# Attention tail of the second layer reworked: value products and output projections done for two query tiles at a time, with the projection result moved into the rotating shared PSUM banks

A Trainium2 kernel in raw Bass, reviewed for correctness before it was run.

## The reference

~~~python
import numpy as np
import jax
import jax.numpy as jnp
def _softmax(x, axis=-1):
    return jax.nn.softmax(x, axis=axis)
def _gelu(x):
    return jax.nn.gelu(x, approximate=True)
def _silu(x):
    return jax.nn.silu(x)
def _sigmoid(x):
    return jax.nn.sigmoid(x)
def _layernorm(x, axis=-1, eps=1e-05):
    m = jnp.mean(x, axis=axis, keepdims=True)
    v = jnp.var(x, axis=axis, keepdims=True)
    return (x - m) / jnp.sqrt(v + eps)
def _scatter_add(tgt, idx, src, axis=0):
    return tgt.at[idx].add(src)
def _segment_sum(src, seg, n):
    return jax.ops.segment_sum(src, seg, n)
kernel_name = 'mk_sandwich_d1_jaxref_r8_199340'
def setup_inputs(seed: int=0):
    np.random.seed(seed)
    _w = jnp.asarray
    def _L0_attn_setup():
        import jax, jax.numpy as jnp
        import numpy as np
        H = 16
        CHUNK = 64
        EPS = 1e-05
        def _forward(x, wq, wk, wv, wo, fq1_w, fq1_b, fq2_w, fq2_b, fk1_w, fk1_b, fk2_w, fk2_b, norm_w):
            B, L, D = x.shape
            dk = D // H
            def proj(w):
                return (x @ w.T).reshape(B, L, H, dk).transpose(0, 2, 1, 3)
            q, k, v = (proj(wq), proj(wk), proj(wv))
            q = (q @ fq1_w.T + fq1_b) * (q @ fq2_w.T + fq2_b)
            k = (k @ fk1_w.T + fk1_b) * (k @ fk2_w.T + fk2_b)
            scale = dk ** (-0.5)
            n = L // CHUNK
            qc = q.reshape(B, H, n, CHUNK, dk) * scale
            kc = k.reshape(B, H, n, CHUNK, dk)
            vc = v.reshape(B, H, n, CHUNK, dk)
            kv = jnp.einsum('bhncd,bhnce->bhnde', kc, vc)
            kv = jnp.cumsum(kv, axis=2)
            kv = jnp.concatenate([jnp.zeros_like(kv[:, :, :1]), kv[:, :, :-1]], axis=2)
            inter = jnp.einsum('bhncd,bhnde->bhnce', qc, kv)
            s = jnp.einsum('bhncd,bhnmd->bhncm', qc, kc)
            mask = jnp.tril(jnp.ones((CHUNK, CHUNK), bool))
            s = jnp.where(mask, s, 0.0)
            intra = jnp.einsum('bhncm,bhnmd->bhncd', s, vc)
            o = (inter + intra).reshape(B, H, L, dk)
            o = o * jax.lax.rsqrt(jnp.mean(o * o, axis=-1, keepdims=True) + EPS) * norm_w
            o = o.transpose(0, 2, 1, 3).reshape(B, L, D)
            return o @ wo.T
        key = jax.random.key(seed)
        ks = jax.random.split(key, 16)
        B, L, D = (2, 512, 256)
        dk = D // H
        g = 2 ** (-2.5)
        def xav(k, n):
            lim = g * np.sqrt(6.0 / (2 * n))
            return jax.random.uniform(k, (n, n), jnp.float32, -lim, lim)
        return {'x': jax.random.normal(ks[0], (B, L, D), jnp.float32), 'wq': xav(ks[1], D), 'wk': xav(ks[2], D), 'wv': xav(ks[3], D), 'wo': xav(ks[4], D), 'fq1_w': xav(ks[5], dk), 'fq1_b': jnp.zeros((dk,), jnp.float32), 'fq2_w': xav(ks[6], dk), 'fq2_b': jnp.zeros((dk,), jnp.float32), 'fk1_w': xav(ks[7], dk), 'fk1_b': jnp.zeros((dk,), jnp.float32), 'fk2_w': xav(ks[8], dk), 'fk2_b': jnp.zeros((dk,), jnp.float32), 'norm_w': jnp.ones((dk,), jnp.float32)}
    _L0_attn_in = _L0_attn_setup()
    def _L0_ffn_setup():
        import jax, jax.numpy as jnp
        import numpy as np
        B, S, H = (1, 128, 256)
        NH, NKV, D = (32, 8, 64)
        GROUPS = NH // NKV
        E, F, TOPK = (8, 1024, 2)
        EPS = 1e-05
        def rmsnorm(x, w):
            return x * jax.lax.rsqrt(jnp.mean(x * x, axis=-1, keepdims=True) + EPS) * w
        def attention(h, wq, wk, wv, wo):
            b, s, _ = h.shape
            q = (h @ wq).reshape(b, s, NH, D).transpose(0, 2, 1, 3)
            k = (h @ wk).reshape(b, s, NKV, D).transpose(0, 2, 1, 3)
            v = (h @ wv).reshape(b, s, NKV, D).transpose(0, 2, 1, 3)
            k = jnp.repeat(k, GROUPS, axis=1)
            v = jnp.repeat(v, GROUPS, axis=1)
            scores = jnp.einsum('bhqd,bhkd->bhqk', q, k) / jnp.sqrt(jnp.float32(D))
            causal = jnp.tril(jnp.ones((s, s), bool))
            scores = jnp.where(causal, scores, jnp.finfo(scores.dtype).min)
            attn = jax.nn.softmax(scores, axis=-1)
            out = jnp.einsum('bhqk,bhkd->bhqd', attn, v)
            out = out.transpose(0, 2, 1, 3).reshape(b, s, NH * D)
            return out @ wo
        def moe(h, gate_w, w1, w2, w3):
            b, s, hd = h.shape
            t = h.reshape(-1, hd)
            T = t.shape[0]
            probs = jax.nn.softmax(t @ gate_w, axis=-1)
            topw, topi = jax.lax.top_k(probs, TOPK)
            topw = topw / jnp.sum(topw, axis=-1, keepdims=True)
            combine = jnp.zeros((T, E), t.dtype).at[jnp.arange(T)[:, None], topi].add(topw)
            up = jnp.einsum('th,ehf->etf', t, w1)
            gated = jax.nn.relu(up) * jnp.einsum('th,ehf->etf', t, w3)
            down = jnp.einsum('etf,efh->eth', gated, w2)
            out = jnp.einsum('eth,te->th', down, combine)
            return out.reshape(b, s, hd)
        key = jax.random.key(seed)
        ks = jax.random.split(key, 12)
        sc = 0.02
        return {'x': jax.random.normal(ks[0], (B, S, H), dtype=jnp.float32), 'ln1_w': jnp.ones((H,), jnp.float32), 'wq': jax.random.normal(ks[1], (H, NH * D), jnp.float32) * sc, 'wk': jax.random.normal(ks[2], (H, NKV * D), jnp.float32) * sc, 'wv': jax.random.normal(ks[3], (H, NKV * D), jnp.float32) * sc, 'wo': jax.random.normal(ks[4], (NH * D, H), jnp.float32) * sc, 'ln2_w': jnp.ones((H,), jnp.float32), 'gate_w': jax.random.normal(ks[5], (H, E), jnp.float32) * sc, 'w1': jax.random.normal(ks[6], (E, H, F), jnp.float32) * sc, 'w2': jax.random.normal(ks[7], (E, F, H), jnp.float32) * sc, 'w3': jax.random.normal(ks[8], (E, H, F), jnp.float32) * sc}
    _L0_ffn_in = _L0_ffn_setup()
    _d = {'L0_attn_x': _L0_attn_in['x'], 'L0_attn_wq': _L0_attn_in['wq'], 'L0_attn_wk': _L0_attn_in['wk'], 'L0_attn_wv': _L0_attn_in['wv'], 'L0_attn_wo': _L0_attn_in['wo'], 'L0_attn_fq1_w': _L0_attn_in['fq1_w'], 'L0_attn_fq1_b': _L0_attn_in['fq1_b'], 'L0_attn_fq2_w': _L0_attn_in['fq2_w'], 'L0_attn_fq2_b': _L0_attn_in['fq2_b'], 'L0_attn_fk1_w': _L0_attn_in['fk1_w'], 'L0_attn_fk1_b': _L0_attn_in['fk1_b'], 'L0_attn_fk2_w': _L0_attn_in['fk2_w'], 'L0_attn_fk2_b': _L0_attn_in['fk2_b'], 'L0_attn_norm_w': _L0_attn_in['norm_w'], 'L0_ffn_ln1_w': _L0_ffn_in['ln1_w'], 'L0_ffn_wq': _L0_ffn_in['wq'], 'L0_ffn_wk': _L0_ffn_in['wk'], 'L0_ffn_wv': _L0_ffn_in['wv'], 'L0_ffn_wo': _L0_ffn_in['wo'], 'L0_ffn_ln2_w': _L0_ffn_in['ln2_w'], 'L0_ffn_gate_w': _L0_ffn_in['gate_w'], 'L0_ffn_w1': _L0_ffn_in['w1'], 'L0_ffn_w2': _L0_ffn_in['w2'], 'L0_ffn_w3': _L0_ffn_in['w3']}
    _x0 = _d['L0_attn_x']
    _d['L0_attn_x'] = jax.random.normal(jax.random.fold_in(jax.random.key(seed), 1), (2, 1024, 256), dtype=_x0.dtype)
    del _x0
    return _d
def reference(L0_attn_x, L0_attn_wq, L0_attn_wk, L0_attn_wv, L0_attn_wo, L0_attn_fq1_w, L0_attn_fq1_b, L0_attn_fq2_w, L0_attn_fq2_b, L0_attn_fk1_w, L0_attn_fk1_b, L0_attn_fk2_w, L0_attn_fk2_b, L0_attn_norm_w, L0_ffn_ln1_w, L0_ffn_wq, L0_ffn_wk, L0_ffn_wv, L0_ffn_wo, L0_ffn_ln2_w, L0_ffn_gate_w, L0_ffn_w1, L0_ffn_w2, L0_ffn_w3):
    def _L0_attn_ref(x, wq, wk, wv, wo, fq1_w, fq1_b, fq2_w, fq2_b, fk1_w, fk1_b, fk2_w, fk2_b, norm_w):
        import jax, jax.numpy as jnp
        import numpy as np
        H = 16
        CHUNK = 64
        EPS = 1e-05
        def _forward(x, wq, wk, wv, wo, fq1_w, fq1_b, fq2_w, fq2_b, fk1_w, fk1_b, fk2_w, fk2_b, norm_w):
            B, L, D = x.shape
            dk = D // H
            def proj(w):
                return (x @ w.T).reshape(B, L, H, dk).transpose(0, 2, 1, 3)
            q, k, v = (proj(wq), proj(wk), proj(wv))
            q = (q @ fq1_w.T + fq1_b) * (q @ fq2_w.T + fq2_b)
            k = (k @ fk1_w.T + fk1_b) * (k @ fk2_w.T + fk2_b)
            scale = dk ** (-0.5)
            n = L // CHUNK
            qc = q.reshape(B, H, n, CHUNK, dk) * scale
            kc = k.reshape(B, H, n, CHUNK, dk)
            vc = v.reshape(B, H, n, CHUNK, dk)
            kv = jnp.einsum('bhncd,bhnce->bhnde', kc, vc)
            kv = jnp.cumsum(kv, axis=2)
            kv = jnp.concatenate([jnp.zeros_like(kv[:, :, :1]), kv[:, :, :-1]], axis=2)
            inter = jnp.einsum('bhncd,bhnde->bhnce', qc, kv)
            s = jnp.einsum('bhncd,bhnmd->bhncm', qc, kc)
            mask = jnp.tril(jnp.ones((CHUNK, CHUNK), bool))
            s = jnp.where(mask, s, 0.0)
            intra = jnp.einsum('bhncm,bhnmd->bhncd', s, vc)
            o = (inter + intra).reshape(B, H, L, dk)
            o = o * jax.lax.rsqrt(jnp.mean(o * o, axis=-1, keepdims=True) + EPS) * norm_w
            o = o.transpose(0, 2, 1, 3).reshape(B, L, D)
            return o @ wo.T
        return _forward(x, wq, wk, wv, wo, fq1_w, fq1_b, fq2_w, fq2_b, fk1_w, fk1_b, fk2_w, fk2_b, norm_w)
    def _L0_ffn_ref(x, ln1_w, wq, wk, wv, wo, ln2_w, gate_w, w1, w2, w3):
        import jax, jax.numpy as jnp
        import numpy as np
        B, S, H = (1, 128, 256)
        NH, NKV, D = (32, 8, 64)
        GROUPS = NH // NKV
        E, F, TOPK = (8, 1024, 2)
        EPS = 1e-05
        def rmsnorm(x, w):
            return x * jax.lax.rsqrt(jnp.mean(x * x, axis=-1, keepdims=True) + EPS) * w
        def attention(h, wq, wk, wv, wo):
            b, s, _ = h.shape
            q = (h @ wq).reshape(b, s, NH, D).transpose(0, 2, 1, 3)
            k = (h @ wk).reshape(b, s, NKV, D).transpose(0, 2, 1, 3)
            v = (h @ wv).reshape(b, s, NKV, D).transpose(0, 2, 1, 3)
            k = jnp.repeat(k, GROUPS, axis=1)
            v = jnp.repeat(v, GROUPS, axis=1)
            scores = jnp.einsum('bhqd,bhkd->bhqk', q, k) / jnp.sqrt(jnp.float32(D))
            causal = jnp.tril(jnp.ones((s, s), bool))
            scores = jnp.where(causal, scores, jnp.finfo(scores.dtype).min)
            attn = jax.nn.softmax(scores, axis=-1)
            out = jnp.einsum('bhqk,bhkd->bhqd', attn, v)
            out = out.transpose(0, 2, 1, 3).reshape(b, s, NH * D)
            return out @ wo
        def moe(h, gate_w, w1, w2, w3):
            b, s, hd = h.shape
            t = h.reshape(-1, hd)
            T = t.shape[0]
            probs = jax.nn.softmax(t @ gate_w, axis=-1)
            topw, topi = jax.lax.top_k(probs, TOPK)
            topw = topw / jnp.sum(topw, axis=-1, keepdims=True)
            combine = jnp.zeros((T, E), t.dtype).at[jnp.arange(T)[:, None], topi].add(topw)
            up = jnp.einsum('th,ehf->etf', t, w1)
            gated = jax.nn.relu(up) * jnp.einsum('th,ehf->etf', t, w3)
            down = jnp.einsum('etf,efh->eth', gated, w2)
            out = jnp.einsum('eth,te->th', down, combine)
            return out.reshape(b, s, hd)
        h = x + attention(rmsnorm(x, ln1_w), wq, wk, wv, wo)
        return h + moe(rmsnorm(h, ln2_w), gate_w, w1, w2, w3)
    x = L0_attn_x
    x = x + _layernorm(_L0_attn_ref(_layernorm(x, axis=-1), L0_attn_wq, L0_attn_wk, L0_attn_wv, L0_attn_wo, L0_attn_fq1_w, L0_attn_fq1_b, L0_attn_fq2_w, L0_attn_fq2_b, L0_attn_fk1_w, L0_attn_fk1_b, L0_attn_fk2_w, L0_attn_fk2_b, L0_attn_norm_w), axis=-1)
    x = x + _layernorm(_L0_ffn_ref(_layernorm(x, axis=-1), L0_ffn_ln1_w, L0_ffn_wq, L0_ffn_wk, L0_ffn_wv, L0_ffn_wo, L0_ffn_ln2_w, L0_ffn_gate_w, L0_ffn_w1, L0_ffn_w2, L0_ffn_w3), axis=-1)
    return x
_drawn_inputs = setup_inputs
def setup_inputs(seed=0):
    import zlib
    import numpy as np
    out = dict(_drawn_inputs(seed))
    spreads = {'L0_attn_fq1_b': (0.0, 0.1),
     'L0_attn_fq2_b': (0.0, 0.1),
     'L0_attn_fk1_b': (0.0, 0.1),
     'L0_attn_fk2_b': (0.0, 0.1),
     'L0_attn_norm_w': (1.0, 0.2),
     'L0_ffn_ln1_w': (1.0, 0.6),
     'L0_ffn_ln2_w': (1.0, 0.6)}
    factors = {'L0_ffn_wq': 8.0,
     'L0_ffn_wk': 8.0,
     'L0_ffn_gate_w': 4.102,
     'L0_ffn_w1': 4.45,
     'L0_ffn_w2': 3.707,
     'L0_ffn_w3': 3.686}
    for name, (base, spread) in spreads.items():
        noise = np.random.default_rng([zlib.crc32(name.encode()), seed]).standard_normal(out[name].shape)
        drawn = base * np.exp(spread * noise) if base else spread * noise
        out[name] = jnp.asarray(drawn.astype(out[name].dtype))
    for name, factor in factors.items():
        out[name] = (out[name] * factor).astype(out[name].dtype)
    return out
~~~

## The kernel before

This version passed the check below.

Parts that the change does not touch are left out, as marked.

~~~python
from contextlib import ExitStack
import concourse.bass as bass
from concourse import mybir
F32 = mybir.dt.float32
F32R = mybir.dt.float32r
BF16 = mybir.dt.bfloat16
U32 = mybir.dt.uint32
ALU = mybir.AluOpType
ACT = mybir.ActivationFunctionType
AX = mybir.AxisListType
P = 128
D = 256
KB = D // P
BATCH, SEQ = 2, 1024
NT = BATCH * SEQ // P
TB = SEQ // P
DK = 16
HB = P // DK
NH, NKV, DH = 32, 8, 64
G = NH // NKV
E, F = 8, 1024
FB = F // P
TOPK = 2
NS = TOPK * NT + E - 1
UR = 3
assert NS % UR == 0
RUN = NS // UR
HALF = SEQ // 2
PAIRS = TB * (TB + 1) // 2
EPS = 1e-5
MASKED = -1e30
NCONST = 29
ROWS = 4
HR = HB // ROWS
ROUTED = 13
NSEQ = NKV * BATCH
TILES = NSEQ * TB
STEP_ITEM = ["H0", "H1", "H2", "V2", "F0", "F1", "F2", "V1"]
def item_of(t):
    n, ct = divmod(t, TB)
    kind, i = STEP_ITEM[ct]
    if kind == "H":
        item = n, int(i), 1
    elif kind == "F":
        item = n + 1, int(i), 0
    else:
        item = n + (i == "1"), "V", int(i) - 1
    return item if item[0] < NSEQ else None
def blocks_before(t):
    n, ct = divmod(t, TB)
    return n * PAIRS + ct * (ct + 1) // 2
def third(t, p):
    blocks = t % TB + 1
    return range(blocks * p // 3, blocks * (p + 1) // 3)
FIRST_ITEMS = [(0, 0, 0), (0, 1, 0), (0, 2, 0), (0, "V", 0)]
TURNS = FIRST_ITEMS + [x for t in range(TILES + 1)
                       for x in ([(t - 1, m) for p in range(3) for m in third(t - 1, p)] if t else []) + ([item_of(t)] if t < TILES and item_of(t) else [])]
TURN_OF = {x: i for i, x in enumerate(TURNS)}
def place_in_half(n, half):
    return 2 * HALF if half else n % 2 * HALF
def build(nc, a, out):
    ctx = ExitStack()
    with ctx:
        def sb(name, shape, dt=F32):
            return ctx.enter_context(nc.sbuf_tensor(name, shape, dt))
        def wait_alone(engine, sem, value):
            value = engine.to_reg(value)
            engine.wait_ge(S("constants_ready"), NCONST)
            engine.wait_ge(sem, value)
        def turned_bank(t, k):
            return wide[:, 2 * t + k, :] if t < 2 else bank[2 * (t - 2) + k][:]
        def score_bank(t, h):
            if t % TB < TB // 2:
                return wide[:, h, :]
            return wide[:, 2 * (h % 2):2 * (h % 2) + 2, :].rearrange("p a b -> p (a b)")
        def x_pairs(x, s):
            return x[:].rearrange("p (b t) d -> p b t d", b=BATCH)[:, :, bass.ds(s, 1)].rearrange("p b o d -> p b (o d)")
# ... lines 78 to 82 left out
        def S(name):
            if name not in sems:
                sems[name] = ctx.enter_context(nc.semaphore(name))
            return sems[name]
        bank = [ctx.enter_context(nc.psum_tensor(f"bank{i}", [P, 512], F32)) for i in range(4)]
        wide = ctx.enter_context(nc.psum_tensor("wide", [P, 4, 512], F32))
# ... lines 89 to 99 left out
        arena = sb("arena", [P, UR * 3 * KB * F])
        def part(at, n, pattern, **dims):
            return arena[:, at:at + n].rearrange(pattern, **dims)
        w_size = KB * F
# ... lines 104 to 154 left out
        ves = {name: ve[:, i] for i, name in enumerate(("ao", "x1", "y"))}
        rstds = {name: rstd[:, i] for i, name in enumerate(("ao", "x1", "y"))}
        aon = stage1(5).rearrange("p (b d) -> p b d", b=BATCH)
        rn = stage1(6).rearrange("p (b d) -> p b d", b=BATCH)
        ysum = sb("ysum", [P, BATCH])
        junk = stage1(7).rearrange("p (b d) -> p b d", b=BATCH)
        wq_g = sb("wq_g", [P, 2, KB, G * DH])
        wkv_g = sb("wkv_g", [P, 2, KB, 2 * DH])
        vT = sb("vT", [DH, SEQ])
        vt = sb("vt", [P, 2, TB, DH])
        probs = [part(i * G * SEQ, G * SEQ, "p (h m) -> p h m", h=G) for i in range(2)]
        nmax = sb("nmax", [P, 2, G])
        rsum = sb("rsum", [P, 2, G])
        rinv = sb("rinv", [P, 2, G])
        pT = [[part(2 * G * SEQ + (i * TB + m) * G * P, G * P, "p (o c) -> p (o c)", o=1) for m in range(TB)] for i in range(2)]
        shared = [bank[0], bank[1], bank[3]]
        def bank_of(what):
            return shared[TURN_OF[what] % 3][:]
        causal = part(4 * G * SEQ + 8 * P, SEQ, "p (o c) -> p (o c)", o=1)
        oT = sb("oT", [P, 2, P])
        hss = sb("hss", [P, NT])
        hve = sb("hve", [P, NT])
        hrstd = sb("hrstd", [P, NT])
        hmean = sb("hmean", [P, NT, 2])
        stf = sb("stf", [P, NT, 6])
        hT = part(0, KB * NT * P, "p (k n) -> p k n", k=KB)
        squares = part(KB * NT * P, NT * D, "p (t d) -> p t d", t=NT)
        t_all = rT_all[:].rearrange("p k n -> p (k n)").rearrange("p (t c) -> p t c", t=NT)
        glog = sb("glog", [P, NT, E])
        gmax = sb("gmax", [P, NT])
        gsum = sb("gsum", [P, NT])
        top = sb("top", [P, NT, 8])
        topi = sb("topi", [P, NT, 8], U32)
        topf = sb("topf", [P, NT, TOPK])
        topw = sb("topw", [P, NT, TOPK])
# ... lines 190 to 223 left out
        tbuf = nc.dram_tensor("tbuf", (NT * P, D), F32, kind="Internal").ap()
        hbuf = nc.dram_tensor("hbuf", (NT * P + P, D), F32, kind="Internal").ap()
        with ExitStack() as early:
            def sb_early(name, shape, dt):
                return early.enter_context(nc.sbuf_tensor(name, shape, dt))
# ... lines 229 to 231 left out
        C = TOPK * NT
# ... lines 233 to 252 left out
        def _(sp):
# ... lines 254 to 267 left out
            def load_group(g):
                sp.dma_start(wq_g[:, g % 2], wq_v[:, :, g * (G * DH):(g + 1) * (G * DH)]).then_inc(S(f"wq_loaded{g % 2}"), 16)
                sp.dma_start(wkv_g[:, g % 2, :, 0:DH], wk_v[:, :, g * DH:(g + 1) * DH]).then_inc(S(f"wk_loaded{g % 2}"), 16)
                sp.dma_start(wkv_g[:, g % 2, :, DH:2 * DH], wv_v[:, :, g * DH:(g + 1) * DH]).then_inc(S(f"wv_loaded{g % 2}"), 16)
            load_group(0)
            load_group(1)
            sp.wait_ge(S("rT_ready"), TB)
            for u in range(2):
                for g in range(NKV):
                    sp.dma_start(wo2[u * DH:(u + 1) * DH, g], wo_v[u][:, g]).then_inc(S("wo2_loaded"), 16)
            for g in range(2, NKV):
                sp.wait_ge(S("projected"), 6 * BATCH * (g - 1))
                load_group(g)
            w1_v = a["L0_ffn_w1"].rearrange("e (k p) f -> p e k f", p=P)
            w3_v = a["L0_ffn_w3"].rearrange("e (k p) f -> p e k f", p=P)
            w2_v = a["L0_ffn_w2"].rearrange("e (f p) d -> p e f d", p=P)
            h_v = hbuf[0:NT * P].rearrange("(t p) d -> p t d", p=P)
            t_v = tbuf.rearrange("(t p) d -> p t d", p=P)
            sp.wait_ge(S("acc_done"), BATCH * NKV * TB - TB)
            sp.dma_start(h_v[:, 0:TB], acc[:, 0:TB]).then_inc(S("h_stored"), 16)
            sp.wait_ge(S("acc_done"), BATCH * NKV * TB)
            sp.dma_start(h_v[:, TB:NT], acc[:, TB:NT]).then_inc(S("h_stored"), 16)
            for i in range(4):
                tiles = slice(i * (NT // 4), (i + 1) * (NT // 4))
                sp.wait_ge(S("t_ready"), i + 1)
                sp.dma_start(t_v[:, tiles], t_all[:, tiles]).then_inc(S("t_stored"), 16)
            sp.wait_ge(S("slots_known"), 1)
            with sp.Fori(0, NS // UR) as it:
                for u in range(UR):
                    sp.wait_ge(S(f"slot_done{u}"), it)
                    slot = it + u * RUN
                    e = sp.value_load(slotei[0:1, bass.ds(slot, 1)], min_val=0, max_val=E - 1)
                    fresh = sp.value_load(freshi[0:1, bass.ds(slot, 1)], min_val=0, max_val=1)
                    sp.dma_start(w1_e[u], w1_v[:, bass.ds(e, 1)].rearrange("p o k f -> p (o k) f"), cond=fresh != 0).then_inc(S(f"w1_loaded{u}"), 16)
                    sp.dma_start(w3_e[u], w3_v[:, bass.ds(e, 1)].rearrange("p o k f -> p (o k) f"), cond=fresh != 0).then_inc(S(f"w3_loaded{u}"), 16)
                    sp.dma_start(w2_e[u], w2_v[:, bass.ds(e, 1)].rearrange("p o f d -> p (o f) d"), cond=fresh != 0).then_inc(S(f"w2_loaded{u}"), 16)
            sp.wait_ge(S("added"), 16 * NS)
            for q in range(4):
                tiles = slice(q * (NT // 4), (q + 1) * (NT // 4))
                sp.dma_start(acc[:, tiles], h_v[:, tiles]).then_inc(S(f"h_loaded{q}"), 16)
            out_v = out.rearrange("b (t p) d -> p (b t) d", p=P)
            for q in range(NT // 2):
# ... lines 310 to 313 left out
        def _(gp):
# ... lines 315 to 355 left out
            nc.gpsimd.tensor_scalar(bd[:], headmask[:].rearrange("p (h o) -> p h o", o=1).to_broadcast([P, HB, DK]), 1.0 / DK, None, ALU.mult).then_inc(S("constants_ready"), 1)
            nc.gpsimd.tensor_tensor(rowpairs[:], headmask[:, 0:2 * HR], headmask[:, 2 * HR:4 * HR], ALU.add).then_inc(S("constants_ready"), 1)
            gp.wait_ge(S("constants_ready"), NCONST - 1)
            nc.gpsimd.tensor_tensor(rowmask[:], rowpairs[:, 0:HR], rowpairs[:, HR:2 * HR], ALU.add).then_inc(S("constants_ready"), 1)
            def power(i, n, dst, src, asked, given):
                gp.wait_ge(S(asked), i + 1)
# ... lines 362 to 367 left out
            def pair_step(s):
                front, mid, back = s < TB, 1 <= s <= TB, 2 <= s <= TB + 1
                if back:
                    power(s - 2, BATCH, rstds["ao"], ves["ao"], "ve_ao", "rstd_ao")
                    gp.wait_ge(S("aon_ready"), s - 1)
                    xb = x_pairs(x_all, s - 2)
                    nc.gpsimd.tensor_tensor(xb, xb, aon, ALU.add).then_inc(S("x1_ready"), 1)
                if mid and s < TB:
                    gp.wait_ge(S("o_psum"), s)
                    gp.wait_ge(S("kvt_ready"), s)
                    nc.gpsimd.tensor_tensor(state, state, kvt, ALU.add).then_inc(S("state_ready"), 1)
                if front:
                    gp.wait_ge(S("qT_ready"), s + 1)
# ... lines 381 to 390 left out
            def double(n, half):
# ... lines 392 to 394 left out
                if i:
                    gp.wait_ge(S("k_doubled"), i)
                nc.gpsimd.tensor_copy(khi[DH:P, cols], khi[0:DH, cols]).then_inc(S("khi_doubled"), 1)
                gp.wait_ge(S("khi_doubled"), i + 1)
                gp.wait_ge(S("klo_ready"), i + 1)
                nc.gpsimd.tensor_copy(klo[DH:P, cols], klo[0:DH, cols]).then_inc(S("k_doubled"), 1)
            gp.wait_ge(S("rT_ready"), TB)
            nc.gpsimd.memset(causal, 0.0).then_inc(S("causal_ready"), 1)
# ... lines 403 to 423 left out
            for e in range(NS):
# ... lines 425 to 429 left out
                if e:
                    gp.wait_ge(S("added"), 16 * e)
                nc.gpsimd.indirect_dma_start(out=hbuf, out_offset=bass.IndirectOffsetOnAxis(ap=torow[:, slot:slot + 1], axis=0),
                                             in_=y_sb[u][:], in_offset=None, compute_op=ALU.add).then_inc(S("added"), 16)
            for q in range(NT // 2):
                gp.wait_ge(S("fn_ready"), q + 1)
                nc.gpsimd.tensor_tensor(x_all[:, 2 * q:2 * q + 2], x_all[:, 2 * q:2 * q + 2], acc[:, 2 * q:2 * q + 2], ALU.add).then_inc(S("out_ready"), 1)
        @block.scalar
        def _(act):
            act.dma_start(x_all[:], a["L0_attn_x"].rearrange("b (t p) d -> p (b t) d", p=P)).then_inc(S("x_loaded"), 16)
            act.wait_ge(S("small_psum"), 1)
            nc.scalar.copy(smallr[:], bank[3][:, 4 * DK:4 * DK + 5]).then_inc(S("smallr_ready"), 1)
            act.wait_ge(S("smallr_ready"), 1)
            nc.scalar.activation(fbias_q[:], smallr[:, 0:1], ACT.Copy, scale=DK ** -0.5).then_inc(S("fbias_q_ready"), 1)
            act.wait_ge(S("fbias_q_ready"), 1)
            act.wait_ge(S("wT_psum"), 1)
            nc.scalar.copy(wvT, bank[2][:].rearrange("p (k d) -> p k d", k=KB)).then_inc(S("wT_ready"), 1)
            act.wait_ge(S("wT_psum"), 2)
            nc.scalar.activation(woT, bank[3][:].rearrange("p (k d) -> p k d", k=KB), ACT.Copy, scale=normw).then_inc(S("wT_ready"), 1)
            for n in range(4):
                act.wait_ge(S("wfeat_psum"), n + 1)
                nc.scalar.copy(wfeat[:, n], wide[:, n, :].rearrange("p (k d) -> p k d", k=KB)).then_inc(S("wfeat_ready"), 1)
            def whole(x):
                return x.rearrange("p k b c -> p (k b c)")
            def normal_x(s):
                act.wait_ge(S("xnmr_ready"), 1 if s == 0 else 2)
                if s:
                    act.wait_ge(S("xnT_psum"), s)
# ... lines 458 to 461 left out
            def pair_step(s):
                front, mid, back, last = s < TB, 1 <= s <= TB, 2 <= s <= TB + 1, 3 <= s
                if front:
                    act.wait_ge(S("xnT_psum"), s + 1)
                    if s:
                        act.wait_ge(S("v_psum"), s)
                    nc.scalar.copy(whole(xnT[:]), bank[3][:]).then_inc(S("xnT_ready"), 1)
                if last:
                    act.wait_ge(S("rT_psum"), s - 2)
# ... lines 471 to 488 left out
                if front:
# ... lines 490 to 506 left out
                    act.wait_ge(S("ktok_psum"), s + 1)
                    nc.scalar.copy(whole(ktok), bank[1][:]).then_inc(S("ktok_ready"), 1)
                if back:
                    tile = x_pairs(acc, s - 2)
# ... lines 511 to 514 left out
                if mid:
                    act.wait_ge(S("ao_psum"), s)
                    if s > 1:
                        act.wait_ge(S("aon_ready"), s - 1)
                    nc.scalar.copy(aos, bank[0][:].rearrange("p (b d) -> p b d", b=BATCH)).then_inc(S("aos_ready"), 1)
                if s + 1 < TB:
                    normal_x(s + 1)
# ... lines 522 to 533 left out
            for s in range(TB + 3):
                pair_step(s)
            def evacuate(item):
                n, i, half = item
                if i == "V":
# ... lines 539 to 542 left out
                if i == 0:
                    nc.scalar.copy(khi[0:DH, at:at + HALF], src[0:DH]).then_inc(S("khi_ready"), 1)
                    nc.scalar.copy(vT[:, half * HALF:(half + 1) * HALF], src[DH:P]).then_inc(S("vT_ready"), 1)
                else:
                    for u in range(2):
                        ins = nc.scalar.activation(qhl[0:DH, 2 * (i - 1) + u, at:at + HALF], src[u * DH:(u + 1) * DH], ACT.Copy, scale=DH ** -0.5)
                    ins.then_inc(S("qhi_ready"), 1)
            def exponent(t, h):
                w = (t % TB + 1) * P
                act.wait_ge(S("nmax_ready"), G * t + h + 1)
                nc.scalar.activation(probs[t % 2][:, h, 0:w], probs[t % 2][:, h, 0:w], ACT.Exp, bias=nmax[:, t % 2, h:h + 1], scale=-1.0,
                                     accum_out=rsum[:, t % 2, h:h + 1]).then_inc(S("exp_done"), 1)
            def evacuate_part(t, p):
                for m in third(t, p):
                    j = blocks_before(t) + m
                    act.wait_ge(S("pT_psum"), j + 1)
                    nc.scalar.copy(pT[t % 2][m], bank_of((t, m))).then_inc(S("pT_ready"), 1)
            nc.scalar.activation(gmax[:, 0:1], eps[:], ACT.Exp).then_inc(S("table_loaded"), 1)
            act.wait_ge(S("table_loaded"), 2)
            for item in FIRST_ITEMS:
                evacuate(item)
            for t in range(TILES + 2):
                scored, turning, weighing = t < TILES, 1 <= t <= TILES, t >= 2
                if t and t <= TILES and item_of(t - 1):
                    evacuate(item_of(t - 1))
                if scored:
                    exponent(t, 0)
                if weighing:
                    act.wait_ge(S("o2_psum"), t - 1)
                    nc.scalar.copy(oT[:], bank[2][:, 0:2 * P].rearrange("p (j c) -> p j c", j=2)).then_inc(S("oT_ready"), 1)
                if turning:
                    evacuate_part(t - 1, 0)
                if scored:
                    exponent(t, 1)
                if turning:
                    evacuate_part(t - 1, 1)
                if scored:
                    exponent(t, 2)
                if turning:
                    evacuate_part(t - 1, 2)
                if scored:
                    exponent(t, 3)
            act.wait_ge(S("acc_done"), BATCH * NKV * TB)
            for t in range(NT // 4):
                act.wait_ge(S("hT_psum"), 2 * t + 1)
                nc.scalar.copy(hT[:, 0, t * 4 * P:(t + 1) * 4 * P], turned_bank(t, 0)).then_inc(S("hT0_ready"), 1)
            for i in range(NT):
                ins = nc.scalar.activation(squares[:, i], acc[:, i], ACT.Square, accum_out=hss[:, i:i + 1])
            ins.then_inc(S("hss_ready"), 1)
            act.wait_ge(S("glog_ready"), 1)
            nc.scalar.activation(glog[:], glog[:], ACT.Exp).then_inc(S("gexp_ready"), 1)
            for i in range(NT):
                ins = nc.scalar.activation(t_all[:, i], acc[:, i], ACT.Copy, scale=hrstd[:, i:i + 1])
                if i % 4 == 3:
                    ins.then_inc(S("t_ready"), 1)
            def evacuate_slot(u, n):
                act.wait_ge(S("sT_psum"), n)
                for k in range(KB):
# ... lines 601 to 603 left out
            for e in range(NS):
# ... lines 605 to 614 left out
                if e >= UR:
                    act.wait_ge(S("added"), 16 * (e - UR + 1))
                nc.scalar.activation(y_sb[u][:], bank[u][:, 0:D], ACT.Copy, scale=wrow[:, slot:slot + 1]).then_inc(S(f"y_ready{u}"), 1)
            nc.scalar.activation(gsum[:, 0:1], eps[:], ACT.Sqrt).then_inc(S("table_loaded"), 1)
# ... lines 619 to 630 left out
        def _(v):
# ... lines 632 to 643 left out
            def x_statistics(part):
# ... lines 645 to 652 left out
                v.wait_ge(S("ve_x_mv"), part + 1)
                nc.vector.tensor_scalar(x_part(hve, part), x_part(hmean[:, :, 1], part), EPS, None, ALU.add).then_inc(S("ve_x"), 1)
            def x_shift(part):
                v.wait_ge(S("rstd_x"), part + 1)
# ... lines 657 to 662 left out
            def variance(i, src, name):
# ... lines 664 to 670 left out
                v.wait_ge(S(f"ve_{name}_mv"), i)
                nc.vector.tensor_scalar(ves[name], mv[:, :, 1], EPS, None, ALU.add).then_inc(S("ve_" + name), 1)
            def mask(s, half):
                k, jj = half // 2, half % 2
# ... lines 675 to 678 left out
            def pair_step(s):
# ... lines 680 to 693 left out
                if front:
                    v.wait_ge(S("q1_ready"), s + 1)
                    v.wait_ge(S("q2_psum"), s + 1)
                    nc.vector.scalar_tensor_tensor(out=whole(qT), in0=bank[1][:], scalar=fbias[:, 1:2], in1=whole(q1s),
                                                   op0=ALU.add, op1=ALU.mult).then_inc(S("qT_ready"), 1)
                if back:
                    v.wait_ge(S("x1_ready"), i)
# ... lines 701 to 706 left out
                if front:
                    v.wait_ge(S("k1_ready"), s + 1)
                    v.wait_ge(S("k2_psum"), s + 1)
                    nc.vector.scalar_tensor_tensor(out=whole(kT), in0=bank[1][:], scalar=fbias[:, 3:4], in1=whole(k1s),
                                                   op0=ALU.add, op1=ALU.mult).then_inc(S("kT_ready"), 1)
                if mid:
                    v.wait_ge(S("orstd_ready"), s)
# ... lines 714 to 722 left out
                if back:
                    v.wait_ge(S("yss_ready"), i)
                    nc.vector.tensor_scalar(ves["y"], ysum[:], 1.0 / D, EPS, ALU.mult, ALU.add).then_inc(S("ve_y"), 1)
                if front:
                    v.wait_ge(S("kv_psum"), s + 1)
# ... lines 728 to 737 left out
            v.wait_ge(S("rT_psum"), TB)
            def low_part(item):
                n, i, half = item
                src = bank_of(item)
                at = 0 if i == "V" else place_in_half(n, half)
                if i == "V":
                    v.wait_ge(S("v2_psum"), 2 * n + half + 1)
                    nc.vector.tensor_copy(vt[:, n % 2, half * TB // 2:(half + 1) * TB // 2], src[:, 0:TB // 2 * DH].rearrange("p (t d) -> p t d", d=DH)).then_inc(S("v2_ready"), 1)
                elif i == 0:
                    v.wait_ge(S("khi_ready"), n * 2 + half + 1)
                    v.wait_ge(S("vT_ready"), n * 2 + half + 1)
                    nc.vector.tensor_tensor(klo[0:DH, at:at + HALF], src[0:DH], khi[0:DH, at:at + HALF].bitcast(F32), ALU.subtract).then_inc(S("klo_ready"), 1)
                else:
                    v.wait_ge(S("qhi_ready"), n * 4 + half * 2 + i)
# ... lines 752 to 756 left out
            def maximum(t, h):
                w = (t % TB + 1) * P
                v.wait_ge(S("scores2"), G * t + h + 1)
                nc.vector.tensor_tensor_reduce(out=probs[t % 2][:, h, 0:w], in0=score_bank(t, h)[:, 0:w], in1=causal[:, SEQ - w:SEQ], scale=-1.0, scalar=-MASKED,
                                               op0=ALU.add, op1=ALU.min, accum_out=nmax[:, t % 2, h:h + 1]).then_inc(S("nmax_ready"), 1)
            def normalise(t, h):
                w = (t % TB + 1) * P
                if h % 2 == 0:
                    invert(t, h // 2)
                    v.wait_ge(S("rinv_ready"), 2 * t + h // 2 + 1)
                nc.vector.tensor_scalar(probs[t % 2][:, h, 0:w], probs[t % 2][:, h, 0:w], rinv[:, t % 2, h:h + 1], None, ALU.mult).then_inc(S("probs_ready"), 1)
            def invert(t, pair_):
                v.wait_ge(S("exp_done"), G * t + 2 * pair_ + 2)
                hs = slice(2 * pair_, 2 * pair_ + 2)
                nc.vector.reciprocal(rinv[:, t % 2, hs], rsum[:, t % 2, hs]).then_inc(S("rinv_ready"), 1)
            for item in FIRST_ITEMS:
                low_part(item)
            for t in range(TILES + 2):
                scored, turning, weighing = t < TILES, 1 <= t <= TILES, t >= 2
                item = item_of(t - 1) if turning else None
                if scored:
                    maximum(t, 0)
                if turning:
                    normalise(t - 1, 2)
                    normalise(t - 1, 3)
                if item:
                    low_part(item)
                if scored:
                    maximum(t, 1)
                if scored:
                    maximum(t, 2)
                    normalise(t, 0)
                if weighing:
                    n, ct = divmod(t - 2, TB)
                    v.wait_ge(S("proj2"), t - 1)
                    at = acc[:, n % BATCH * TB + ct]
                    nc.vector.tensor_tensor(at, bank[2][:, 2 * P:2 * P + D], at, ALU.add).then_inc(S("acc_done"), 1)
                if scored:
                    maximum(t, 3)
                    normalise(t, 1)
            v.wait_ge(S("acc_done"), BATCH * NKV * TB)
            for t in range(NT // 4):
                v.wait_ge(S("hT_psum"), 2 * t + 2)
                nc.vector.tensor_copy(hT[:, 1, t * 4 * P:(t + 1) * 4 * P], turned_bank(t, 1)).then_inc(S("hT1_ready"), 1)
            v.wait_ge(S("hss_ready"), 1)
            nc.vector.tensor_scalar(hve[:], hss[:], 1.0 / D, EPS, ALU.mult, ALU.add).then_inc(S("ve_h"), 1)
            v.wait_ge(S("rstd_h"), 1)
            steps = [0]
            def step(ins):
                steps[0] += 1
                ins.then_inc(S("router_steps"), 1)
                v.wait_ge(S("router_steps"), steps[0])
            def over_experts(x):
                return x.rearrange("p (t o) -> p t o", o=1).to_broadcast([P, NT, E])
            v.wait_ge(S("logits_psum"), 1)
            logits = wide[:, 0, 0:NT * E].rearrange("p (t e) -> p t e", t=NT)
# ... lines 813 to 883 left out
            step(nc.vector.scalar_tensor_tensor(out=tok1[:], in0=found[:, 0], scalar=float(P), in1=found[:, 1], op0=ALU.mult, op1=ALU.add))
            nc.vector.tensor_scalar(fromrow[:], tok1[:], -1.0, 0.0, ALU.add, ALU.max).then_inc(S("fromrow_ready"), 1)
            step(nc.vector.tensor_scalar(away[:], tok1[:], 0.0, nowhere[:, 0:1], ALU.is_equal, ALU.mult))
            nc.vector.scalar_tensor_tensor(out=torow[:], in0=tok1[:], scalar=-1.0, in1=away[:], op0=ALU.add, op1=ALU.add).then_inc(S("torow_ready"), 1)
            shares = topw[:].rearrange("p t k -> p k t")
            step(nc.vector.tensor_copy(wsplit[:, 0], shares))
# ... lines 890 to 898 left out
            step(nc.vector.tensor_tensor(wpart[:], wfound[:, 0], wfound[:, 1], ALU.add))
            nc.vector.tensor_tensor(wrow[:], wpart[:], wfound[:, 2], ALU.add).then_inc(S("weights_known"), 1)
            with v.Fori(0, NS // UR) as it:
                for u in range(UR):
# ... lines 903 to 927 left out
        def _(pe):
            mm = nc.tensor.matmul
            pe.wait_ge(S("constants_ready"), NCONST)
            pe.wait_ge(S("small_loaded"), 16 * 9)
            mm(bank[3][:, 0:4 * DK + 5], rep[:].rearrange("p h e -> p (h e)"), small[:], start=True, stop=True).then_inc(S("small_psum"), 1)
            pe.wait_ge(S("wnat_loaded"), 64)
            pe.wait_ge(S("fdiag_ready"), 1)
# ... lines 935 to 948 left out
            def pair_step(s, front, mid, last):
                def turn(to, src, given):
                    for k in range(KB):
                        for b in range(BATCH):
                            ins = nc.tensor.transpose(to[:, (k * BATCH + b) * P:(k * BATCH + b + 1) * P], src(k, b), ident[:])
                    ins.then_inc(S(given), 1)
                def feature(to, n, given):
                    for f in range(KB):
                        for k in range(KB):
# ... lines 958 to 960 left out
                def score(k):
                    pe.wait_ge(S("qx0_ready" if k == 0 else "qx1_ready"), s + 1)
                    if s or k:
                        pe.wait_ge(S("sm_ready"), 4 * s + 2 * k)
# ... lines 965 to 1010 left out
                if mid:
                    pe.wait_ge(S("osq_ready"), s)
                    mm(bank[3][:], bd[:].rearrange("p h e -> p (h e)"), osq.rearrange("p k b c -> p (k b c)"), start=True, stop=True).then_inc(S("oms_psum"), 1)
                if front:
                    pe.wait_ge(S("q1_ready"), s + 1)
# ... lines 1016 to 1045 left out
                pair_step(s, s < TB, 1 <= s <= TB, s >= 3)
            pe.wait_ge(S("rT_ready"), TB)
            def wait_taken(item):
                n, i, half = item
                if i == "V":
                    pe.wait_ge(S("v2_ready"), 2 * n + half + 1)
                elif i == 0:
                    pe.wait_ge(S("klo_ready"), 2 * n + half + 1)
                else:
                    pe.wait_ge(S("qlo_ready"), 4 * n + 2 * half + i)
            def wait_bank(what):
                if TURN_OF[what] >= 3:
                    before = TURNS[TURN_OF[what] - 3]
                    if len(before) == 3:
                        wait_taken(before)
                    else:
                        pe.wait_ge(S("pT_ready"), blocks_before(before[0]) + before[1] + 1)
            def project(item):
                n, i, half = item
                wait_bank(item)
                to = bank_of(item)
                if i == "V":
                    pe.wait_ge(S("vT_ready"), 2 * n + half + 1)
                    for x in range(TB // 2):
                        cols = (half * TB // 2 + x) * P
                        ins = nc.tensor.transpose(to[:, x * DH:(x + 1) * DH], vT[:, cols:cols + P], ident[0:DH, 0:DH])
                    ins.then_inc(S("v2_psum"), 1)
                    return
                g, b = divmod(n, BATCH)
                if half == i == b == 0:
                    for name in ("wq_loaded", "wk_loaded", "wv_loaded"):
                        pe.wait_ge(S(f"{name}{g % 2}"), 16 * (g // 2 + 1))
                for k in range(KB):
                    w = wkv_g[:, g % 2, k] if i == 0 else wq_g[:, g % 2, k, (i - 1) * P:i * P]
                    at = b * SEQ + half * HALF
                    ins = mm(to, w, rT_all[:, k, at:at + HALF], start=(k == 0), stop=(k == KB - 1))
# ... lines 1082 to 1091 left out
            def score(t, h):
# ... lines 1093 to 1103 left out
                w = (ct + 1) * P
                at = place_in_half(n, ct >= TB // 2) + ct % (TB // 2) * P
                q = qhl[:, h, at:at + P]
                for half in range(1 if w <= HALF else 2):
                    lo, cols = place_in_half(n, half), min(w - half * HALF, HALF)
                    dst = score_bank(t, h)[:, half * HALF:half * HALF + cols]
                    mm(dst, q, khi[:, lo:lo + cols], start=True, stop=False)
                    ins = mm(dst, q, klo[:, lo:lo + cols], start=False, stop=True)
                ins.then_inc(S("scores2"), 1)
            def turn_part(t, p):
                for m in third(t, p):
                    wait_bank((t, m))
                    to = bank_of((t, m))
                    if m == 0:
                        pe.wait_ge(S("probs_ready"), G * (t + 1))
                    for h in range(G):
                        ins = nc.tensor.transpose(to[:, h * P:(h + 1) * P], probs[t % 2][:, h, m * P:(m + 1) * P], ident[:])
                    ins.then_inc(S("pT_psum"), 1)
            def values(t):
                n, ct = divmod(t, TB)
                if t:
                    pe.wait_ge(S("acc_done"), t)
                for m in range(ct + 1):
                    pe.wait_ge(S("pT_ready"), blocks_before(t) + m + 1)
                    if m == ct and ct % (TB // 2) == 0:
                        pe.wait_ge(S("v2_ready"), 2 * n + 1 + ct // (TB // 2))
                    for u in range(2):
                        ins = mm(bank[2][u * DH:(u + 1) * DH, 0:2 * P], vt[:, n % 2, m], pT[t % 2][m][:, u * 2 * P:(u + 1) * 2 * P],
                                 start=(m == 0), stop=(m == ct))
                ins.then_inc(S("o2_psum"), 1)
            def project_out(t):
                if t == 0:
                    pe.wait_ge(S("wo2_loaded"), 16 * 2 * NKV)
                pe.wait_ge(S("oT_ready"), t + 1)
                for j in range(2):
                    ins = mm(bank[2][:, 2 * P:2 * P + D], oT[:, j], wo2[:, t // (BATCH * TB), j], start=(j == 0), stop=(j == 1))
                ins.then_inc(S("proj2"), 1)
            for item in FIRST_ITEMS:
                project(item)
            for t in range(TILES + 2):
                scored, turning, weighing = t < TILES, 1 <= t <= TILES, t >= 2
                if scored:
                    score(t, 0)
                if weighing:
                    values(t - 2)
                if scored:
                    score(t, 1)
                if turning:
                    turn_part(t - 1, 0)
                if scored:
                    score(t, 2)
                if turning:
                    turn_part(t - 1, 1)
                if weighing:
                    project_out(t - 2)
                if scored:
                    score(t, 3)
                if turning:
                    turn_part(t - 1, 2)
                if scored and item_of(t):
                    project(item_of(t))
            pe.wait_ge(S("acc_done"), BATCH * NKV * TB)
            for t in range(NT // 4):
                for k in range(KB):
                    for q in range(4):
                        ins = nc.tensor.transpose(turned_bank(t, k)[:, q * P:(q + 1) * P], acc[:, 4 * t + q, k * P:(k + 1) * P], ident[:])
                    ins.then_inc(S("hT_psum"), 1)
            pe.wait_ge(S("gate_ready"), 1)
            for i in range(NT):
                pe.wait_ge(S("hT0_ready"), i // 4 + 1)
                pe.wait_ge(S("hT1_ready"), i // 4 + 1)
                for k in range(KB):
                    ins = mm(wide[:, 0, i * E:(i + 1) * E], hT[:, k, i * P:(i + 1) * P], gate[:, k], start=(k == 0), stop=(k == KB - 1))
            ins.then_inc(S("logits_psum"), 1)
            pe.wait_ge(S("router_steps"), ROUTED)
            mm(bank[0][:, 0:E * NT], tri[:], picked[:].rearrange("p e t -> p (e t)"), start=True, stop=True)
            mm(bank[1][:, 0:E * NT], ones[:], picked[:].rearrange("p e t -> p (e t)"), start=True, stop=True).then_inc(S("ranks_psum"), 1)
            pe.wait_ge(S("worth_ready"), 1)
            for c in range(C):
# ... lines 1183 to 1219 left out
_INS = ["L0_attn_x", "L0_attn_wq", "L0_attn_wk", "L0_attn_wv", "L0_attn_wo", "L0_attn_fq1_w", "L0_attn_fq1_b", "L0_attn_fq2_w",
        "L0_attn_fq2_b", "L0_attn_fk1_w", "L0_attn_fk1_b", "L0_attn_fk2_w", "L0_attn_fk2_b", "L0_attn_norm_w", "L0_ffn_ln1_w",
        "L0_ffn_wq", "L0_ffn_wk", "L0_ffn_wv", "L0_ffn_wo", "L0_ffn_ln2_w", "L0_ffn_gate_w", "L0_ffn_w1", "L0_ffn_w2", "L0_ffn_w3"]
def kernel(**inputs):
# ... lines 1224 to 1228 left out
    for name in _INS:
        x = _np.ascontiguousarray(inputs[name])
        arrays[f"in_{name}"] = x
        aps[name] = nc.dram_tensor(f"in_{name}", x.shape, mybir.dt.from_np(x.dtype), kind="ExternalInput").ap()
    out = nc.dram_tensor("out_0", (BATCH, SEQ, D), F32, kind="ExternalOutput").ap()
# ... lines 1234 to 1237 left out
~~~

## The change

The value product, the copy to `oT`, the output projection and the accumulation into `acc` used to run once per query tile, all through `bank[2]`. The new version runs them once per two tiles (`weighed_in`). `bank[2]` then holds only value products for both tiles, and the projection takes a turn (`("O", s)`) in the three shared banks. This removes the per-tile wait of PE on `acc_done` and about halves the number of copies, with fewer adds too. The projection moves one step later, so PE need not wait on ScalarE within the same step.

~~~diff
--- before.py
+++ after.py
@@ -51,11 +51,21 @@
     return n * PAIRS + ct * (ct + 1) // 2
 def third(t, p):
     blocks = t % TB + 1
     return range(blocks * p // 3, blocks * (p + 1) // 3)
+def weighed_in(t):
+    return [x for x in (t - 3, t - 2) if 0 <= x < TILES] if t % 2 == 0 else []
+def added(t):
+    return sum(len({x // TB for x in weighed_in(s) if x <= t}) for s in range(2, t + 4, 2))
+STEPS = TILES + 4
 FIRST_ITEMS = [(0, 0, 0), (0, 1, 0), (0, 2, 0), (0, "V", 0)]
-TURNS = FIRST_ITEMS + [x for t in range(TILES + 1)
-                       for x in ([(t - 1, m) for p in range(3) for m in third(t - 1, p)] if t else []) + ([item_of(t)] if t < TILES and item_of(t) else [])]
+def turns_of(t):
+    turning = 1 <= t <= TILES
+    blocks = [[(t - 1, m) for m in third(t - 1, p)] if turning else [] for p in range(3)]
+    out = [("O", t - 1)] if weighed_in(t - 1) else []
+    item = [item_of(t)] if t < TILES and item_of(t) else []
+    return out + blocks[0] + blocks[1] + blocks[2] + item
+TURNS = FIRST_ITEMS + [x for t in range(STEPS) for x in turns_of(t)]
 TURN_OF = {x: i for i, x in enumerate(TURNS)}
 def place_in_half(n, half):
     return 2 * HALF if half else n % 2 * HALF
 def build(nc, a, out):
@@ -170,9 +180,9 @@
         shared = [bank[0], bank[1], bank[3]]
         def bank_of(what):
             return shared[TURN_OF[what] % 3][:]
         causal = part(4 * G * SEQ + 8 * P, SEQ, "p (o c) -> p (o c)", o=1)
-        oT = sb("oT", [P, 2, P])
+        oT = sb("oT", [P, 2, 2, P])
         hss = sb("hss", [P, NT])
         hve = sb("hve", [P, NT])
         hrstd = sb("hrstd", [P, NT])
         hmean = sb("hmean", [P, NT, 2])
@@ -282,11 +292,11 @@
             w3_v = a["L0_ffn_w3"].rearrange("e (k p) f -> p e k f", p=P)
             w2_v = a["L0_ffn_w2"].rearrange("e (f p) d -> p e f d", p=P)
             h_v = hbuf[0:NT * P].rearrange("(t p) d -> p t d", p=P)
             t_v = tbuf.rearrange("(t p) d -> p t d", p=P)
-            sp.wait_ge(S("acc_done"), BATCH * NKV * TB - TB)
+            sp.wait_ge(S("acc_done"), added(TILES - TB - 1))
             sp.dma_start(h_v[:, 0:TB], acc[:, 0:TB]).then_inc(S("h_stored"), 16)
-            sp.wait_ge(S("acc_done"), BATCH * NKV * TB)
+            sp.wait_ge(S("acc_done"), added(TILES - 1))
             sp.dma_start(h_v[:, TB:NT], acc[:, TB:NT]).then_inc(S("h_stored"), 16)
             for i in range(4):
                 tiles = slice(i * (NT // 4), (i + 1) * (NT // 4))
                 sp.wait_ge(S("t_ready"), i + 1)
@@ -560,17 +570,18 @@
             nc.scalar.activation(gmax[:, 0:1], eps[:], ACT.Exp).then_inc(S("table_loaded"), 1)
             act.wait_ge(S("table_loaded"), 2)
             for item in FIRST_ITEMS:
                 evacuate(item)
-            for t in range(TILES + 2):
-                scored, turning, weighing = t < TILES, 1 <= t <= TILES, t >= 2
+            for t in range(STEPS):
+                scored, turning = t < TILES, 1 <= t <= TILES
                 if t and t <= TILES and item_of(t - 1):
                     evacuate(item_of(t - 1))
                 if scored:
                     exponent(t, 0)
-                if weighing:
-                    act.wait_ge(S("o2_psum"), t - 1)
-                    nc.scalar.copy(oT[:], bank[2][:, 0:2 * P].rearrange("p (j c) -> p j c", j=2)).then_inc(S("oT_ready"), 1)
+                if weighed_in(t):
+                    n = 2 * P * len(weighed_in(t))
+                    act.wait_ge(S("o2_psum"), t // 2)
+                    nc.scalar.copy(oT[:].rearrange("p x j c -> p (x j c)")[:, 0:n], bank[2][:, 0:n]).then_inc(S("oT_ready"), 1)
                 if turning:
                     evacuate_part(t - 1, 0)
                 if scored:
                     exponent(t, 1)
@@ -581,9 +592,9 @@
                 if turning:
                     evacuate_part(t - 1, 2)
                 if scored:
                     exponent(t, 3)
-            act.wait_ge(S("acc_done"), BATCH * NKV * TB)
+            act.wait_ge(S("acc_done"), added(TILES - 1))
             for t in range(NT // 4):
                 act.wait_ge(S("hT_psum"), 2 * t + 1)
                 nc.scalar.copy(hT[:, 0, t * 4 * P:(t + 1) * 4 * P], turned_bank(t, 0)).then_inc(S("hT0_ready"), 1)
             for i in range(NT):
@@ -770,10 +781,10 @@
                 hs = slice(2 * pair_, 2 * pair_ + 2)
                 nc.vector.reciprocal(rinv[:, t % 2, hs], rsum[:, t % 2, hs]).then_inc(S("rinv_ready"), 1)
             for item in FIRST_ITEMS:
                 low_part(item)
-            for t in range(TILES + 2):
-                scored, turning, weighing = t < TILES, 1 <= t <= TILES, t >= 2
+            for t in range(STEPS):
+                scored, turning = t < TILES, 1 <= t <= TILES
                 item = item_of(t - 1) if turning else None
                 if scored:
                     maximum(t, 0)
                 if turning:
@@ -782,20 +793,24 @@
                 if item:
                     low_part(item)
                 if scored:
                     maximum(t, 1)
+                if weighed_in(t - 1):
+                    tiles = weighed_in(t - 1)
+                    v.wait_ge(S("proj2"), (t - 1) // 2)
+                    new = bank_of(("O", t - 1))[:, 0:D * len(tiles)].rearrange("p (x d) -> p x d", d=D)
+                    for n in sorted({x // TB for x in tiles}):
+                        xs_ = [x for x in tiles if x // TB == n]
+                        at, lo = xs_[0] % (BATCH * TB), tiles.index(xs_[0])
+                        old = acc[:, at:at + len(xs_)]
+                        nc.vector.tensor_tensor(old, new[:, lo:lo + len(xs_)], old, ALU.add).then_inc(S("acc_done"), 1)
                 if scored:
                     maximum(t, 2)
                     normalise(t, 0)
-                if weighing:
-                    n, ct = divmod(t - 2, TB)
-                    v.wait_ge(S("proj2"), t - 1)
-                    at = acc[:, n % BATCH * TB + ct]
-                    nc.vector.tensor_tensor(at, bank[2][:, 2 * P:2 * P + D], at, ALU.add).then_inc(S("acc_done"), 1)
                 if scored:
                     maximum(t, 3)
                     normalise(t, 1)
-            v.wait_ge(S("acc_done"), BATCH * NKV * TB)
+            v.wait_ge(S("acc_done"), added(TILES - 1))
             for t in range(NT // 4):
                 v.wait_ge(S("hT_psum"), 2 * t + 2)
                 nc.vector.tensor_copy(hT[:, 1, t * 4 * P:(t + 1) * 4 * P], turned_bank(t, 1)).then_inc(S("hT1_ready"), 1)
             v.wait_ge(S("hss_ready"), 1)
@@ -1057,8 +1072,10 @@
                 if TURN_OF[what] >= 3:
                     before = TURNS[TURN_OF[what] - 3]
                     if len(before) == 3:
                         wait_taken(before)
+                    elif before[0] == "O":
+                        pe.wait_ge(S("acc_done"), added(weighed_in(before[1])[-1]))
                     else:
                         pe.wait_ge(S("pT_ready"), blocks_before(before[0]) + before[1] + 1)
             def project(item):
                 n, i, half = item
@@ -1118,52 +1135,56 @@
                         pe.wait_ge(S("probs_ready"), G * (t + 1))
                     for h in range(G):
                         ins = nc.tensor.transpose(to[:, h * P:(h + 1) * P], probs[t % 2][:, h, m * P:(m + 1) * P], ident[:])
                     ins.then_inc(S("pT_psum"), 1)
-            def values(t):
-                n, ct = divmod(t, TB)
-                if t:
-                    pe.wait_ge(S("acc_done"), t)
-                for m in range(ct + 1):
-                    pe.wait_ge(S("pT_ready"), blocks_before(t) + m + 1)
-                    if m == ct and ct % (TB // 2) == 0:
-                        pe.wait_ge(S("v2_ready"), 2 * n + 1 + ct // (TB // 2))
-                    for u in range(2):
-                        ins = mm(bank[2][u * DH:(u + 1) * DH, 0:2 * P], vt[:, n % 2, m], pT[t % 2][m][:, u * 2 * P:(u + 1) * 2 * P],
-                                 start=(m == 0), stop=(m == ct))
+            def values(s):
+                if s > 2:
+                    pe.wait_ge(S("oT_ready"), s // 2 - 1)
+                for x, t in enumerate(weighed_in(s)):
+                    n, ct = divmod(t, TB)
+                    for m in range(ct + 1):
+                        pe.wait_ge(S("pT_ready"), blocks_before(t) + m + 1)
+                        if m == ct and ct % (TB // 2) == 0:
+                            pe.wait_ge(S("v2_ready"), 2 * n + 1 + ct // (TB // 2))
+                        for u in range(2):
+                            ins = mm(bank[2][u * DH:(u + 1) * DH, x * 2 * P:(x + 1) * 2 * P], vt[:, n % 2, m], pT[t % 2][m][:, u * 2 * P:(u + 1) * 2 * P],
+                                     start=(m == 0), stop=(m == ct))
                 ins.then_inc(S("o2_psum"), 1)
-            def project_out(t):
-                if t == 0:
+            def project_out(s):
+                wait_bank(("O", s))
+                to = bank_of(("O", s))
+                if s == 2:
                     pe.wait_ge(S("wo2_loaded"), 16 * 2 * NKV)
-                pe.wait_ge(S("oT_ready"), t + 1)
-                for j in range(2):
-                    ins = mm(bank[2][:, 2 * P:2 * P + D], oT[:, j], wo2[:, t // (BATCH * TB), j], start=(j == 0), stop=(j == 1))
+                pe.wait_ge(S("oT_ready"), s // 2)
+                for x, t in enumerate(weighed_in(s)):
+                    for j in range(2):
+                        ins = mm(to[:, x * D:(x + 1) * D], oT[:, x, j], wo2[:, t // (BATCH * TB), j], start=(j == 0), stop=(j == 1))
                 ins.then_inc(S("proj2"), 1)
             for item in FIRST_ITEMS:
                 project(item)
-            for t in range(TILES + 2):
-                scored, turning, weighing = t < TILES, 1 <= t <= TILES, t >= 2
+            for t in range(STEPS):
+                scored, turning = t < TILES, 1 <= t <= TILES
                 if scored:
                     score(t, 0)
-                if weighing:
-                    values(t - 2)
+                if weighed_in(t):
+                    values(t)
+                if weighed_in(t - 1):
+                    project_out(t - 1)
                 if scored:
                     score(t, 1)
                 if turning:
                     turn_part(t - 1, 0)
                 if scored:
                     score(t, 2)
                 if turning:
                     turn_part(t - 1, 1)
-                if weighing:
-                    project_out(t - 2)
                 if scored:
                     score(t, 3)
                 if turning:
                     turn_part(t - 1, 2)
                 if scored and item_of(t):
                     project(item_of(t))
-            pe.wait_ge(S("acc_done"), BATCH * NKV * TB)
+            pe.wait_ge(S("acc_done"), added(TILES - 1))
             for t in range(NT // 4):
                 for k in range(KB):
                     for q in range(4):
                         ins = nc.tensor.transpose(turned_bank(t, k)[:, q * P:(q + 1) * P], acc[:, 4 * t + q, k * P:(k + 1) * P], ident[:])
~~~

## The check

The check is the build for the chip, then a run in the instruction-level simulator with its race detector on. The run must end, and the outputs must be finite and agree with the reference within bounds. The ways it can end:

A. it passes
B. a data race: two accesses to the same memory (SBUF, PSUM or DRAM) that nothing orders, a PSUM bank conflict among them
C. a semaphore race: a wait that different increments can meet, or an increment or clear that is not ordered with a wait and can change what the wait sees
D. deadlock or hang: instructions wait on each other for ever, whether the build finds the cycle, the simulator stops, or the run times out
E. NaN or inf turns up in an output or on the way
F. wrong values: finite, but they differ from the reference by more than the check allows
G. a read of memory that was never written or still holds another tile's data, or an access out of bounds
H. the build refuses the kernel: no space, an operand or instruction that the hardware rules do not allow, or a check of the builder such as low-precision accumulation
I. the chip stops the program with an error

## The review, before the run

**Grouping and counts.** TILES is 128 and STEPS is 132. `weighed_in` gives [0] at s=2, [1,2] at 4, up to [125,126] at 128 and [127] at 130. That is 65 groups and every tile appears once. `o2_psum`, `oT_ready` and `proj2` each rise once per group, and the waits `t // 2`, `s // 2` and `(t - 1) // 2` match.

`acc_done` rises once per sequence present in a group. Fifteen pairs such as (7,8) and (119,120) straddle a sequence, so the total is 65+15=80. `added(127)` sums to 80. `added(119)` is 60 groups, plus 14 straddles, plus the first half of s=122, which is 75. The add for tile 119 comes before the one for tile 120 because of `sorted`. SP therefore stores `acc[:, 0:TB]` only when it is final. VectorE is the only incrementer.

**Turn order.** PE in step t runs `project_out(t - 1)`, the three `turn_part` calls, then `project(item_of(t))`. `turns_of` lists them in the same order. `weighed_in(-1)` and `weighed_in(0)` are empty, so the first steps index nothing missing. `("O", s)` cannot collide with `(t, m)` or with a three-part item, and `wait_bank` handles all three kinds.

**Deadlock over the shared banks (least trusted).**
- O(t-1) exists only for odd t. Its turn three back is always a block of tile t-2: that tile has 2, 4, 6 or 8 blocks, and in the two-block case the H2 item follows. ScalarE frees the block in its step t-1, which needs nothing from PE step t.
- The turn three after O waits on `acc_done`. With 1, 3, 5 or 7 blocks it falls in step t+1, `turn_part(.., 2)`, `turn_part(.., 1)` and `turn_part(.., 1)` respectively.
- VectorE adds after `maximum(t, 1)`, which needs only `score(t, 1)`. PE issues that before any of these turns.
- VectorE's `low_part` before it needs `evacuate(item_of(t - 1))`, the first thing ScalarE does in step t. No cycle exists.
- The tail is clean: O(128) follows (127,5) by three turns, and O(130) follows (127,6).

**`bank[2]`.** `values(s)` waits `oT_ready >= s // 2 - 1`, so the previous copy is finished. Both tiles fill columns 0:512. The x=1 `start` clears written-bits after x=0 has finished accumulating. The PSUM page of the Trainium skill says that only bits are cleared, not data. The passing logits code already packs sequential groups into one bank this way.

**`oT` reuse.** ScalarE's copy for s overwrites what `project_out(s-2)` read. The old `acc_done` wait no longer covers this. PE issues `project_out(s-2)` in step s-1, before `values(s)`, and the copy waits for `o2_psum` from the last matmul of `values(s)`. The Trainium skill's TensorE page states that matmuls complete in program order. The kernel already relies on that wherever only the last `ins` of a group increments.

**`pT` reuse.** An odd tile is now read one step later, at s=t+3, the step in which ScalarE evacuates tile t+2 into the same buffer. The `o2_psum` wait precedes `evacuate_part(t - 1, 0)` there, and the new transposes follow `values` on PE. Safe.

**`vt` reuse.** Sequence n-1 is last read at step 8n+2. The slot is rewritten from VectorE step 8n+8 at the earliest. Safe.

**`acc`.** Index `x % 16` is right, including (15,16), which maps to 15 and 0 in separate instructions. The same tile returns 16 tiles later. By then PE has waited on the earlier `acc_done` through `wait_bank`, so `proj2` orders the VectorE read after its own write.

**Shapes.** `oT` flattens as (x j c), which matches the columns of `bank[2]`. The partial groups copy only 256 columns and read only x=0. `wo2` is chosen per tile by `t // 16`. The add has one PSUM input.

**Later users.** The `hT` transposes wait for 80, which follows the last read of every bank through `proj2`.

**Open.** `oT` grows by 1 KiB per partition and the full SBUF tally is not visible. Hidden lines might also use an old count, though all visible `acc_done` waits were converted.

Chances: A 90%, B 3%, C 1%, D 2%, E 0.5%, F 1%, G 0.5%, H 1.5%, I 0.5%.

Forecast: A

## The result

The version passed the check. It also gave the right result on a Trainium2 chip.

## Which parts matter

Each of these was run through the same check:

- the change without its part at lines 286 to 572 (from `sp.wait_ge(S("acc_done"), BATCH * NKV * TB - TB)`) of the kernel before: was refused by the build ("AssertionError: tensor_copy free size mismatch: AP[0] has 512 elements per partition, AP[1] has 256 elements per partition /   line 1254, in kernel: build(nc, aps, out) /   line 447, in build: @block.scalar")
- the change without its part at lines 1061 to 1139 (from `else:`) of the kernel before: was refused by the build ("AssertionError: matmul output partition dimension mismatch: expected 256 (lhsT free dimension), but got 128 /   line 1249, in kernel: build(nc, aps, out) /   line 942, in build: @block.tensor")

## Why

The version passed, and by reading, each hazard below is closed by an order in the code. The broken variants described here were not run, except for the two build refusals at the end.

**Counts.** The 128 tiles fall into 65 groups. Fifteen groups span two sequences and make two adds each, so `acc_done` ends at 65 + 15 = 80. `added` counts sequences per group, and every visible wait on `acc_done` takes its value from it. `added(119)` is 75, and the 75th increment is tile 119's add, because the adds run over `sorted({x // TB for x in tiles})`. A wait left at `BATCH * NKV * TB`, which is 128, could never be met. Counting one add per group would instead release a shared bank while its second add might still be reading.

**Order of turns.** `turns_of` lists the projection, three block parts and the item, which is the order in which PE calls them. Placed after the blocks in the list only, the projection could wait on a block that PE issues later, and PE would hold itself up.

**Holding a shared bank.** The turn three after a projection waits on `acc_done`. In step t, for a tile of 5 or 7 blocks, that turn lies in `turn_part(t - 1, 1)`. PE issues `score(t, 1)` earlier and `score(t, 3)` later. VectorE adds after `maximum(t, 1)`, so it can finish. Had the add been placed after `maximum(t, 3)`, PE would wait in `turn_part(t - 1, 1)` for the add. VectorE would wait for `score(t, 3)`, which comes later on PE: a deadlock. Placing it after `maximum(t, 2)` would not close that cycle.

**`bank[2]`.** PE waits `pe.wait_ge(S("oT_ready"), s // 2 - 1)` before refilling it. The loop takes all of tile x=0 before x=1. The second tile's `start` clears the written-bits of the whole bank on those quadrants but leaves the data, and nothing adds to x=0 afterwards. On the chip, with the `m` loop outside the `x` loop, x=0's next matmul would overwrite its partial sum and give wrong values.

**`oT`.** PE issues `project_out(s-2)` before `values(s)`. ScalarE overwrites `oT` only after `act.wait_ge(S("o2_psum"), t // 2)`, which the last matmul of `values(s)` raises. This rests on PE finishing matmuls in order. Issuing the projection after the next `values` would leave its reads of `oT` unordered against the copy.

**`pT`.** An odd tile t is read at step t+3, when tile t+2 is turned into the same buffers. PE runs `values` before `turn_part`, so `pT_psum` cannot rise for new blocks before the old ones are read. ScalarE's wait on `o2_psum` gives the same order.

**`vt`.** The transposes into a slot's next contents follow the last `values` on PE, and VectorE waits `v.wait_ge(S("v2_psum"), 2 * n + half + 1)` before writing.

**What the runs with a part left out show.** Both stopped at the build. Without the part from the SP waits on, the old full copy met the doubled `oT`: 512 elements against 256. Without the PE part, `oT[:, j]` covered both halves of one tile: 256 against 128. They prove that the new shape needs its new readers and writers. They do not test the semaphore counts, the turn order or the place of the add. Those rest on the counting above and on the pass. No timing was shown, so the intended speed gain is not settled.

## On a chip

The kernel also gave the right result on a Trainium2 chip, so nothing observed is left unexplained there. A pass and a right result do not show every possible engine timing. Two behaviours that the argument needs on silicon, matmuls completing in program order and `start` clearing bits but not data, rest on the Trainium skill's TensorE and PSUM pages.

## The review in hindsight

The forecast was right. The deciding step was placing each wait in PE's own order: "The turn three after O waits on `acc_done`", worked out for 1, 3, 5 and 7 blocks, and then checking that `maximum(t, 1)` needs only a score issued before those turns. Recounting the straddling pairs to reach 80 and 75 closed the other large risk.

There is one real weakness. The `vt` paragraph says "Safe" from step numbers on two different engines. Step numbers order nothing across engines. The order comes from the wait on `v2_psum`, raised by transposes that PE issues after the last `values` of the old contents. The conclusion holds, but that line should have been quoted. The two items left open, the SBUF space and old counts in unseen lines, were stated as such. The pass shows that the space sufficed and that no old count in those lines caused a failure in this run.

## What to carry to other kernels

When increments are batched, recompute the total and every intermediate wait, and look at batches that split unevenly, as a batch over a sequence boundary did here. When a result joins a rotating set of banks, compare the list of turns with the issue order, then find the wait that frees each bank and check that the freeing engine needs nothing the waiter issues later. When an old wait disappears, go over every buffer it used to protect and name the line that orders it now. When two accumulation groups share a PSUM bank on the same quadrants, check that one finishes before the other starts, that their columns are disjoint, and that no other engine touches those quadrants of the bank while PE writes them.
